# A change to a kernel

A Trainium2 kernel in raw Bass. Each change is traced through the code before it is run; then its result is given, and at the end why.

## The inputs

From the reference program:

~~~python
kernel_name = 'mk_adj_resnorm_d4_adj_r2_c87d3d'
~~~

The reference program's inputs, by name, type and shape:

~~~text
x: float32 [128, 64, 384]
adj: float32 [128, 64, 64]
L0_gnn_Wq: float32 [384, 384]
L0_gnn_Wk: float32 [384, 384]
L0_gnn_Wv: float32 [384, 384]
L0_gnn_bv: float32 [384]
L0_gnn_Wo: float32 [384, 384]
L0_gnn_bo: float32 [384]
L1_gnn_Wq: float32 [384, 384]
L1_gnn_bq: float32 [384]
L1_gnn_Wk: float32 [384, 384]
L1_gnn_bk: float32 [384]
L1_gnn_Wv: float32 [384, 384]
L1_gnn_bv: float32 [384]
L1_gnn_beta: float32 []
L2_gnn_Wl: float32 [2, 384, 384]
L2_gnn_bl: float32 [2, 384]
L2_gnn_Ws: float32 [2, 384, 384]
L2_gnn_bs: float32 [2, 384]
L2_gnn_Wr: float32 [2, 384, 384]
L2_gnn_br: float32 [2, 384]
L2_gnn_ln_w: float32 [2, 384]
L2_gnn_ln_b: float32 [2, 384]
L3_gnn_Wq: float32 [384, 384]
L3_gnn_Wk: float32 [384, 384]
L3_gnn_Wv: float32 [384, 384]
L3_gnn_bv: float32 [384]
L3_gnn_Wo: float32 [384, 384]
L3_gnn_bo: float32 [384]
~~~

## The kernel

This version passes the check below. Parts that the changes do not touch are left out, as marked.

~~~python
from contextlib import ExitStack
import concourse.bass as bass
from concourse import mybir
F32 = mybir.dt.float32
F32R = mybir.dt.float32r
ALU = mybir.AluOpType
ACT = mybir.ActivationFunctionType
AX = mybir.AxisListType
P = 128
NODES = 64
D = 384
KT = D // P
HEADS = 12
PAIRS = HEADS // 2
GPU = P // NODES
UNITS = 4
ROWS = P * UNITS
LN_EPS = 1e-5
LN_EPS_INNER = 1e-12
HEAD_STEP = 84
MASKED = -9000000000000000.0
SPLIT = ((0, 0), (1, 0), (0, 1))
def counted(value):
    return not isinstance(value, int) or value > 0
def inside(index, count):
    return not isinstance(index, int) or 0 <= index < count
def over_groups(eng, groups, group, peeled=1):
    pairs = groups // 2
    for par in range(2):
        group(par, 0, par)
    with eng.Fori(1, pairs - peeled) as pair:
        for par in range(2):
            group(pair * 2 + par, pair, par)
    for pair in range(pairs - peeled, pairs):
        for par in range(2):
            group(pair * 2 + par, pair, par)
def spread(src):
    return src.rearrange("(i k c) (a f) -> i a c k f", k=4 * UNITS, c=32, a=4)
def blocks(raw):
    return raw[:, :, :].rearrange("p t n -> p (t n)").rearrange("p (k f) -> p k f", f=D // 4)
class Shared:
    def __init__(self, nc, ctx, first_mat, first_rows):
        def sb(name, shape, dt=F32):
            return ctx.enter_context(nc.sbuf_tensor(name, shape, dt))
# ... lines 45 to 53 left out
        self.W = [sb(f"w{m}", [P, 2, KT, D], F32R) for m in range(4)]
        self.xa = [sb(f"xa{b}", [P, 4 * UNITS, D // 4]) for b in range(2)]
        self.xF = [sb(f"xF{b}", [P, KT, ROWS]) for b in range(2)]
        self.yo = [sb(f"yo{b}", [P, D]) for b in range(2)]
        self.s_out = [nc.alloc_semaphore(f"s_out{b}") for b in range(2)]
        self.xT = [sb(f"xT{b}", [P, 2, KT, ROWS], F32R) for b in range(2)]
        self.s_xa = [nc.alloc_semaphore(f"s_xa{b}") for b in range(2)]
        self.dve_turn, self.act_x, self.low_x, self.dve_wt, self.act_w, self.dve_w = (
            nc.alloc_semaphore(x) for x in ("dve_turn", "act_x", "low_x", "dve_wt", "act_w", "dve_w"))
        self.s_raw = [nc.alloc_semaphore(f"s_raw{m}") for m in range(4)]
        self.c_v2 = nc.alloc_semaphore("c_v2")
        self.loads = [0] * 4
        c_const = nc.alloc_semaphore("c_const")
        c_heads = nc.alloc_semaphore("c_heads")
        with nc.Block() as block:
            def first(queue, parts):
                for j in parts:
                    queue.dma_start(self.xa[0][32 * j:32 * j + 32, :, :], spread(first_rows)[0, j]).then_inc(self.s_xa[0], 16)
                self.load_matrix(queue, 0, first_mat, True, parts)
            @block.sync
            def _(sp):
                first(sp, (0, 1))
            @block.scalar
            def _(act):
                first(act, (2, 3))
            @block.gpsimd
            def _(pool):
                nc.gpsimd.memset(self.ones[:, :], 1.0).then_inc(c_const, 1)
                nc.gpsimd.memset(self.mhalf[:, :], -0.5).then_inc(c_const, 1)
                nc.gpsimd.memset(self.minus[:, :], -1.0).then_inc(c_const, 1)
                nc.gpsimd.memset(self.epst[:, :], LN_EPS).then_inc(c_const, 1)
                nc.gpsimd.memset(self.epsi[:, :], LN_EPS_INNER).then_inc(c_const, 1)
                pool.wait_ge(c_const, 5)
                nc.gpsimd.affine_select(out=self.ident[:, :], in_=self.ones[:, :], compare_op=ALU.is_equal, fill=0.0,
                                        base=0, pattern=[[-1, P]], channel_multiplier=1).then_inc(c_const, 1)
                nc.gpsimd.memset(self.even_odd[:, :], 0.0).then_inc(c_heads, 1)
                pool.wait_ge(c_heads, 1)
                for head in range(4):
                    nc.gpsimd.memset(self.even_odd[32 * head:32 * head + 32, head % 2:head % 2 + 1], 1.0).then_inc(c_heads, 1)
    def load_matrix(self, queue, m, mat, turned, parts=range(4)):
        if m == 3:
            queue.dma_start(self.raw[m][:, :, :], mat.rearrange("(t p) n -> p t n", p=P)).then_inc(self.s_raw[m], 16)
            self.loads[m] += 16
            return
        for a in parts:
            q = slice(32 * a, 32 * a + 32)
            if turned:
                part = mat.rearrange("(k c) (a f) -> a c k f", c=32, a=4)[a]
                queue.dma_start(blocks(self.raw[m])[q, :, :], part).then_inc(self.s_raw[m], 16)
            else:
                part = mat.rearrange("(a t r) n -> a r t n", a=4, r=32)[a]
                queue.dma_start(self.raw[m][q, :, :], part).then_inc(self.s_raw[m], 16)
            self.loads[m] += 16
    def load(self, sp, mats, turned, free=None):
        for m, mat in enumerate(mats):
            if free:
                free(m)
            self.load_matrix(sp, m, mat, turned)
class Feed:
    def __init__(self, k, src, mats, turned, W, turned_before, tiles_turned, tiles_split):
        self.k, self.src_x, self.mats, self.turned, self.W = k, spread(src), mats, turned, W
        self.rows_base, self.w_base, self.wt_base = KT * 16 * k, 3 * KT * k, 3 * KT * turned_before
        self.tiles_turned, self.tiles_split = tiles_turned, tiles_split
class Pass:
    def __init__(self, nc, ctx, tag):
        self.nc, self.ctx, self.tag, self.sems = nc, ctx, tag, []
    def sb(self, name, shape, dt=F32):
        return self.ctx.enter_context(self.nc.sbuf_tensor(f"{self.tag}_{name}", shape, dt))
    def ps(self, name, shape):
        return self.ctx.enter_context(self.nc.psum_tensor(f"{self.tag}_{name}", shape, F32))
    def sem(self, name):
        self.sems.append(self.nc.alloc_semaphore(f"{self.tag}_{name}"))
        return self.sems[-1]
def attention_pass(nc, tag, src, dst, adj, me, row_bias_cols, scale, wo, bv, bo, beta, edge_factor, groups,
                   shared, nxt):
    units = groups * UNITS
# ... lines 130 to 132 left out
    with ExitStack() as ctx:
        a = Pass(nc, ctx, tag)
        W = me.W
# ... lines 136 to 159 left out
        xr = [a.sb(f"xr{b}", [P, D]) for b in range(2)]
        res = [a.sb(f"res{b}", [P, D]) for b in range(2)]
        ln = [a.sb(f"ln{b}", [P, 12]) for b in range(2)]
        yo, s_out = shared.yo, shared.s_out
        out_base = 16 * (units // 2) * me.k
        ps_s = a.ps("ps_s", [P, 2 * 512])
        logits = ps_s[:, 8:8 + HEADS * HEAD_STEP].rearrange("p (h x) -> p h x", x=HEAD_STEP)
        ps_t = a.ps("ps_t", [P, 2 * 512])
        ps_o = a.ps("ps_o", [P, 512])
        ps_y = a.ps("ps_y", [P, 512])
# ... lines 170 to 172 left out
        pe_wo, act_wo, dve_wo = a.sem("pe_wo"), a.sem("act_wo"), a.sem("dve_wo")
# ... lines 174 to 183 left out
        pool_sub, pool_p, pool_ve, pool_rs, pool_v, pool_xr, pool_res = (
            a.sem(x) for x in ("pool_sub", "pool_p", "pool_ve", "pool_rs", "pool_v", "pool_xr", "pool_res"))
        n_small = 2 + (bo is not None) + (2 if row_bias_cols else 0) + (beta is not None)
        steps = 3 * KT
        AHEAD = (("q", 0), ("q", 1), ("q", 2), ("k", 0), ("k", 1), ("k", 2), ("v", 0), ("v", 1), ("v", 2), ("v", 3))
        BETWEEN = (((), (0,), (1,)), ((), (2,), (3,)), ((4,), (5,), (6,)), ((7,), (8,), (9,)))
        BANKS = (0, 1) * 5 if wo else (0, 1, 2, 0, 1, 2, 0, 1, 2, 1)
        def exists(i):
            return inside(i + 1, groups)
        def bank_of(pos):
            return (*ps_p, ps_y)[BANKS[pos]]
        def user_before(i, pos):
            bank = BANKS[pos]
            while True:
                pos -= 1
                if pos < 0:
                    i, pos = i - 1, pos + len(AHEAD)
                if BANKS[pos] == bank:
                    return i, AHEAD[pos]
        def w_bank(step):
            return (ps_s, ps_t)[step % 2][:, step % 4 // 2 * 512:step % 4 // 2 * 512 + 512]
        def next_bank(step):
            return (*ps_p, ps_y)[step % 3][:, :]
        def has_rows(g):
            return inside(g, groups + (2 if nxt else 0))
        block = ctx.enter_context(nc.Block())
        @block.sync
        def _(sp):
            def rows_in(g, gpar):
                if not has_rows(g):
                    return
                if counted(rb + KT * (g - 1)):
                    sp.wait_ge(dve_turn, rb + KT * (g - 1))
                for j in range(4):
                    part = nxt.src_x[g - groups, j] if isinstance(g, int) and g >= groups else me.src_x[g, j]
                    sp.dma_start(xa[gpar][32 * j:32 * j + 32, :, :], part).then_inc(s_xa[gpar], 16)
            for b in range(2):
                if out_base:
                    sp.wait_ge(s_out[b], out_base)
            if me.k == 0:
                shared.load_matrix(sp, 1, me.mats[1], True)
                rows_in(1, 1)
                shared.load_matrix(sp, 3, me.mats[3], False)
            sp.wait_ge(c_zero, 1)
            for odd in range(2):
                heads = bv.rearrange("(a h o d) -> a h o d", a=1, o=2, d=32)[:, :, odd, :]
                sp.dma_start(bvs[64 * odd:64 * odd + 64, :, 32 * odd:32 * odd + 32],
                             heads.to_broadcast([64, PAIRS, 32])).then_inc(s_small, 16)
# ... lines 232 to 241 left out
            def rows(n, i, s):
                if inside(n, units):
                    if counted(n - 1):
                        sp.wait_ge(dve_res if wo else pool_res, n - 1)
                    sp.dma_start(xr[s % 2][:, :], src_u[i, s]).then_inc(s_xr[s % 2], 16)
            def store(n, i, s):
                if inside(n, units):
                    sp.wait_ge(ready_y, n + 1)
                    sp.dma_start(dst_u[i, s], yo[s % 2][:, :]).then_inc(s_out[s % 2], 16)
            def group(i, pair, par):
                for s in range(UNITS):
                    n = i * UNITS + s
                    if s == 0 and inside(i + 1, groups):
                        if counted((i - 1) * UNITS + UNITS):
                            sp.wait_ge(dve_sc, (i - 1) * UNITS + UNITS)
                        sp.dma_start(edge[1 - par][:, :, :], adj_g[i + 1]).then_inc(s_edge[1 - par], 16)
                    if s == 2:
                        rows_in(i + 4, par)
                    rows(n - 1, *((i, s - 1) if s else (i - 1, UNITS - 1)))
                    store(n - 3, *((i, s - 3) if s == 3 else (i - 1, s + 1)))
            rows_in(2, 0)
            rows_in(3, 1)
            over_groups(sp, groups, group, 2)
            rows(units - 1, groups - 1, 3)
            store(units - 3, groups - 1, 1)
            store(units - 2, groups - 1, 2)
            store(units - 1, groups - 1, 3)
            if nxt is None:
                for b in range(2):
                    sp.wait_ge(s_out[b], out_base + 16 * (units // 2))
        @block.gpsimd
        def _(pool):
            def rstd(n, b):
                if inside(n, units):
                    pool.wait_ge(dve_mv, n + 1)
                    nc.gpsimd.tensor_tensor(ln[b][:, 8:9], ln[b][:, 7:8], epst[:, :], ALU.add).then_inc(pool_ve, 1)
                    pool.wait_ge(pool_ve, n + 1)
                    nc.gpsimd.tensor_tensor(ln[b][:, 9:10], ln[b][:, 8:9], mhalf[:, :], ALU.pow).then_inc(pool_rs, 1)
            def value_bias(n, par, s):
                pool.wait_ge(act_v, n + 1)
                got = v2[par][:, GPU * s:GPU * s + GPU, :, :]
                nc.gpsimd.tensor_tensor(got, got, bvs[:, :, :].unsqueeze(1).to_broadcast([P, GPU, PAIRS, 64]),
                                        ALU.add).then_inc(pool_v, 1)
            def output_bias(n, count, b):
                if not inside(n, units) or bo is None:
                    return
                pool.wait_ge(s_xr[b], 16 * (count + 1))
                nc.gpsimd.tensor_tensor(xr[b][:, :], xr[b][:, :], bos[:, :], ALU.add).then_inc(pool_xr, 1)
            def add_rows(n, count, b):
                if not inside(n, units):
                    return
                pool.wait_ge(s_xr[b], 16 * (count + 1))
                pool.wait_ge(dve_o, n + 1)
                if counted(n - 1):
                    pool.wait_ge(ready_y, n - 1)
                nc.gpsimd.tensor_tensor(res[b][:, :], scaled[b][:, :], xr[b][:, :], ALU.add).then_inc(pool_res, 1)
            def rows_low(g, gpar, t):
                if not has_rows(g) or isinstance(g, int) and KT * g + t < me.tiles_split:
                    return
                pool.wait_ge(act_x, rb + KT * g + t + 1)
                nc.gpsimd.tensor_tensor(xT[gpar][:, 1, t, :], xF[gpar][:, t, :], xT[gpar][:, 0, t, :].bitcast(F32),
                                        ALU.subtract).then_inc(low_x, 1)
# ... lines 304 to 336 left out
                else:
                    add_rows(n, n // 2, n % 2)
                rstd(n - 1, 1 - n % 2)
            rstd(units - 1, 1)
        @block.tensor
        def _(pe):
            def output_weights():
                pe.wait_ge(s_raw[3], loaded[3])
                for t in range(KT):
                    if t == 2:
                        pe.wait_ge(dve_wo, 1)
                    for o in range(KT):
                        last = nc.tensor.transpose((ps_o, ps_y)[t % 2][:, o * P:(o + 1) * P],
                                                   raw[3][:, o, t * P:(t + 1) * P], ident[:, :])
                    last.then_inc(pe_wo, 1)
            def ahead(i, par, pos):
                if not exists(i):
                    return
                bank = bank_of(pos)
                at, (kind, o) = user_before(i, pos)
                if kind == "v":
                    if counted(UNITS * (at + 1) + o + 1):
                        pe.wait_ge(act_v, UNITS * (at + 1) + o + 1)
                else:
                    if counted(6 * (at + 1) + (3 if kind == "k" else 0) + o + 1):
                        pe.wait_ge(act_qk, 6 * (at + 1) + (3 if kind == "k" else 0) + o + 1)
                kind, o = AHEAD[pos]
                pe.wait_ge(act_x, rb + KT * (i + 2))
                pe.wait_ge(low_x, rb + KT * (i + 2))
                rows = xT[1 - par]
                if kind == "v":
                    for c, (l, r) in enumerate(SPLIT):
                        for t in range(KT):
                            last = nc.tensor.matmul(bank[:, :D], rows[:, l, t, o * P:(o + 1) * P], W[2][:, r, t, :],
                                                    start=c + t == 0, stop=c == 2 and t == KT - 1)
                else:
                    m = "qk".index(kind)
                    for c, (l, r) in enumerate(SPLIT):
                        for t in range(KT):
                            last = nc.tensor.matmul(bank[:, :], W[m][:, l, t, o * P:(o + 1) * P], rows[:, r, t, :],
                                                    start=c + t == 0, stop=c == 2 and t == KT - 1)
                last.then_inc(pe_p, 1)
            def scores_may(n, i, s):
                if not inside(n, units):
                    return
                if s == 0:
                    pe.wait_ge(act_qk, 6 * (i + 1))
                if counted(n):
                    pe.wait_ge(dve_sc, n)
            def scores(n, par, s):
                for t in range(KT):
                    for g in range(GPU):
                        for r in range(2):
                            c, q = s * P + g * NODES, slice(64 * r, 64 * r + 64)
                            h = PAIRS * r + 2 * t
                            last = nc.tensor.matmul(logits[g * NODES:(g + 1) * NODES, h:h + 2, :NODES],
                                                    qT[par][q, t, c:c + NODES], k2[par][q, t, :, c:c + NODES],
                                                    start=True, stop=True)
                last.then_inc(pe_s, 1)
            def probs_T(n, b):
                if not inside(n, units):
                    return
                pe.wait_ge(pool_p if wo else act_e, n + 1)
                for h in range(PAIRS):
                    if h in (0, 4):
                        if counted(2 * n - 1 + (h == 4)):
                            pe.wait_ge(act_pT, 2 * n - 1 + (h == 4))
                    last = nc.tensor.transpose(ps_t[:, h * P:(h + 1) * P], pr[b][:, 2 * h:2 * h + 2, :], ident[:, :])
                    if h in (3, 5):
                        last.then_inc(pe_t, 1)
            def values(n, par, s):
                if not inside(n, units):
                    return
                pe.wait_ge(act_pT, 2 * (n + 1))
                pe.wait_ge(pool_v, n + 1)
                if wo:
                    if counted(n):
                        pe.wait_ge(act_o, n)
                    else:
                        pe.wait_ge(dve_wo, KT)
                if counted(n):
                    pe.wait_ge(dve_o, n)
                for t in range(KT):
                    for r in range(2):
                        for g in range(GPU):
# ... lines 422 to 427 left out
                            last = nc.tensor.matmul(ps_o[64 * r:64 * r + 64, t * P + g * NODES:t * P + (g + 1) * NODES],
                                                    v2[par][:, GPU * s + g, 2 * t + r, :],
                                                    pT[s % 2][:, KT * r + t, g * NODES:(g + 1) * NODES],
                                                    start=True, stop=True)
                last.then_inc(pe_o, 1)
            def output(n, b):
                if not inside(n, units) or not wo:
                    return
                pe.wait_ge(act_o, n + 1)
                if counted(n):
                    pe.wait_ge(dve_res, n)
                pe.wait_ge(dve_o, n + 1)
                for c, (l, r) in enumerate(SPLIT):
                    for t in range(KT):
                        last = nc.tensor.matmul(ps_y[:, :D], oT[b][:, l, t, :], W[3][:, r, t, :],
                                                start=c + t == 0, stop=c == 2 and t == KT - 1)
                last.then_inc(pe_y, 1)
# ... lines 445 to 452 left out
            def fill(i, par, s, c):
                for pos in BETWEEN[s][c]:
                    ahead(i, par, pos)
# ... lines 456 to 478 left out
        def _(act):
            def weight_high(feed, step, bank):
                m, t = divmod(step, KT)
                if feed.turned:
                    act.wait_ge(dve_wt, feed.wt_base + step + 1)
                else:
                    act.wait_ge(s_raw[m], (loaded if feed is me else shared.loads)[m])
                got = bank[:, :D] if feed.turned else raw[m][:, t, :]
                nc.scalar.activation(feed.W[m][:, 0, t, :], got, ACT.Copy).then_inc(act_w, 1)
            def output_weight_high(t):
                act.wait_ge(pe_wo, t + 1)
                nc.scalar.activation(W[3][:, 0, t, :], (ps_o, ps_y)[t % 2][:, :D], ACT.Copy).then_inc(act_wo, 1)
            def rows_high(g, gpar, t):
                if not has_rows(g) or isinstance(g, int) and KT * g + t < me.tiles_split:
                    return
                act.wait_ge(dve_turn, rb + KT * g + t + 1)
                if counted(g - 1):
                    act.wait_ge(pe_p, 10 * (g - 1))
                nc.scalar.activation(xT[gpar][:, 0, t, :], xF[gpar][:, t, :], ACT.Copy).then_inc(act_x, 1)
            def taken(g, gpar, idx, bank):
                act.wait_ge(pe_p, 10 * g + idx + 1)
# ... lines 500 to 528 left out
            def ahead(i, par, pos):
                if exists(i):
                    kind, o = AHEAD[pos]
                    taken(i + 1, 1 - par, {"q": 0, "k": 3, "v": 6}[kind] + o, bank_of(pos))
            def fill(i, par, s, c):
                for pos in BETWEEN[s][c]:
                    ahead(i, par, pos)
# ... lines 536 to 554 left out
            def probs_T(n, b):
                if not inside(n, units):
                    return
                for half, (lo, hi) in enumerate(((0, 4), (4, 6))):
                    act.wait_ge(pe_t, 2 * n + half + 1)
                    if counted(n - 1):
                        act.wait_ge(pe_o, n - 1)
                    nc.scalar.activation(pT[b][:, lo:hi, :], ps_t[:, lo * P:hi * P].rearrange("p (h q) -> p h q", q=P),
                                         ACT.Copy).then_inc(act_pT, 1)
            def exp(n, b):
                act.wait_ge(pool_sub, n + 1)
                nc.scalar.activation(pr[b][:, :, :], pr[b][:, :, :], ACT.Exp).then_inc(act_e, 1)
            def values(n, b):
                if not inside(n, units) or not wo:
                    return
                act.wait_ge(pe_o, n + 1)
                if counted(n - 1):
                    act.wait_ge(pe_y, n - 1)
                if counted(n - 1):
                    act.wait_ge(dve_o, n - 1)
                nc.scalar.activation(oT[b][:, 0, :, :], ps_o[:, :D].rearrange("p (t q) -> p t q", q=P),
                                     ACT.Copy).then_inc(act_o, 1)
            def normed(n, count, b):
                if not inside(n, units) or not wo:
                    return
                act.wait_ge(dve_mv, n + 1)
                nc.scalar.activation(ln[b][:, 10:11], ln[b][:, 6:7], ACT.Copy, scale=-1.0).then_inc(act_nm, 1)
                act.wait_ge(pool_rs, n + 1)
                act.wait_ge(act_nm, 2 * n + 1)
                nc.scalar.activation(ln[b][:, 11:12], ln[b][:, 10:11], ACT.Copy, scale=ln[b][:, 9:10]).then_inc(act_nm, 1)
                act.wait_ge(act_nm, 2 * n + 2)
                if counted(out_base + 16 * count):
                    act.wait_ge(s_out[b], out_base + 16 * count)
                nc.scalar.activation(yo[b][:, :], res[b][:, :], ACT.Identity, bias=ln[b][:, 11:12],
                                     scale=ln[b][:, 9:10]).then_inc(ready_y, 1)
# ... lines 590 to 617 left out
        def _(dve):
            nc.vector.memset(bvs[:, :, :], 0.0).then_inc(c_zero, 1)
            def weight_turned(feed, step, bank, banks):
                m, t = divmod(step, KT)
                if not feed.turned:
                    return
                dve.wait_ge(s_raw[m], (loaded if feed is me else shared.loads)[m])
                if step >= banks:
                    dve.wait_ge(dve_w, feed.w_base + step - banks + 1)
                nc.vector.transpose(bank[:, :D], blocks(raw[m])[:, :, 32 * t:32 * t + 32]).then_inc(dve_wt, 1)
            def weight_low(feed, step, bank):
                m, t = divmod(step, KT)
                dve.wait_ge(act_w, feed.w_base + step + 1)
                got = bank[:, :D] if feed.turned else raw[m][:, t, :]
                nc.vector.tensor_tensor(feed.W[m][:, 1, t, :], got, feed.W[m][:, 0, t, :].bitcast(F32),
                                        ALU.subtract).then_inc(dve_w, 1)
            def output_weight_low(t):
                dve.wait_ge(act_wo, t + 1)
                nc.vector.tensor_tensor(W[3][:, 1, t, :], (ps_o, ps_y)[t % 2][:, :D], W[3][:, 0, t, :].bitcast(F32),
                                        ALU.subtract).then_inc(dve_wo, 1)
            def rows_turned(g, gpar, t):
                if not has_rows(g) or isinstance(g, int) and KT * g + t < me.tiles_turned:
                    return
                dve.wait_ge(s_xa[gpar], 64 * (8 * me.k + gpair(g, gpar) + 1))
                if counted(rb + KT * (g - 2) + t + 1):
                    dve.wait_ge(act_x, rb + KT * (g - 2) + t + 1)
                    dve.wait_ge(low_x, rb + KT * (g - 2) + t + 1)
                nc.vector.transpose(xF[gpar][:, t, :], xa[gpar][:, :, 32 * t:32 * t + 32]).then_inc(dve_turn, 1)
            def gpair(g, gpar):
                return g // 2 if isinstance(g, int) else pi[0] + 1
            pi = [0]
            def edges(g, pair, gpar):
                if not inside(g, groups):
                    return
                dve.wait_ge(s_edge[gpar], 16 * (pair + 1))
                if beta is not None:
                    dve.wait_ge(dve_bias, g)
                    nc.vector.tensor_scalar(off[:, :, :], edge[gpar][:, :, :], 0.0, MASKED, ALU.is_le, ALU.mult).then_inc(dve_off, 1)
                    dve.wait_ge(dve_off, g + 1)
                    nc.vector.scalar_tensor_tensor(out=sbias[gpar][:, :, :], in0=edge[gpar][:, :, :], scalar=betas[:, 0:1],
                                                   in1=off[:, :, :], op0=ALU.mult, op1=ALU.add).then_inc(dve_bias, 1)
                else:
                    nc.vector.tensor_scalar(sbias[gpar][:, :, :], edge[gpar][:, :, :], edge_factor, 0.0, ALU.mult, ALU.add).then_inc(dve_bias, 1)
            def softmax_max(n, par, s):
                b = s % 2
# ... lines 663 to 674 left out
            def softmax_min(n, s):
                b = s % 2
                if wo:
                    nc.vector.tensor_reduce(st[b][:, 1, :], sc[b][:, :, :], AX.X, ALU.min).then_inc(dve_mn, 1)
# ... lines 679 to 729 left out
            def normed(n, count, b):
                if not inside(n, units) or wo:
                    return
                dve.wait_ge(pool_rs, n + 1)
                dve.wait_ge(dve_mv, n + 1)
                if counted(out_base + 16 * count):
                    dve.wait_ge(s_out[b], out_base + 16 * count)
                nc.vector.tensor_scalar(yo[b][:, :], res[b][:, :], ln[b][:, 6:7], ln[b][:, 9:10], ALU.subtract,
                                        ALU.mult).then_inc(ready_y, 1)
# ... lines 739 to 791 left out
def digcn_pass(nc, tag, dst, adj, me, row_biases, ln_scale, ln_shift, residual_src, groups, shared, nxt):
    units = groups * UNITS
    LEFT, RIGHT, SELF = range(3)
    adj_g = adj.rearrange("(i u p) k -> i p u k", u=UNITS, p=P)
    dst_n = dst.rearrange("(n p) d -> n p d", p=P)
    ends = residual_src is not None
    if ends:
        res_u = residual_src.rearrange("(i u p) d -> i u p d", u=UNITS, p=P)
    with ExitStack() as ctx:
        a = Pass(nc, ctx, tag)
        W = me.W
# ... lines 803 to 809 left out
        after = a.sb("after", [P, P])
        before = a.sb("before", [P, P])
# ... lines 812 to 824 left out
        aT = [a.sb(f"aT{b}", [P, UNITS, P]) for b in range(2)]
        hlr = [a.sb(f"hlr{b}", [P, GPU, D]) for b in range(2)]
        hs = [a.sb(f"hs{b}", [P, D]) for b in range(2)]
        c0 = [a.sb(f"c0{b}", [P, D]) for b in range(2)]
        c1 = [a.sb(f"c1{b}", [P, D]) for b in range(2)]
        c2 = [a.sb(f"c2{b}", [P, D]) for b in range(2)]
        ln = [a.sb(f"ln{b}", [P, 22]) for b in range(2)]
        xr = [a.sb(f"xr{b}", [P, D]) for b in range(2)]
        c3 = [a.sb(f"c3{b}", [P, D]) for b in range(2)]
        yo, s_out = shared.yo, shared.s_out
        out_base = 16 * (units // 2) * me.k
        ps_h = [a.ps(f"ps_h{m}", [P, 512]) for m in range(3)]
        ps_c = a.ps("ps_c", [P, 512])
        ps_u = a.ps("ps_u", [P, 512])
        ps_a = a.ps("ps_a", [P, 512])
        products_all = ps_u[:, :UNITS * NODES].rearrange("p (u c) -> p u c", u=UNITS)
        ps_gain = a.ps("ps_gain", [P, 512])
        ps_shift = a.ps("ps_shift", [P, 512])
        held = ps_gain[:, D:].rearrange("p (j c) -> p j c", j=2)
# ... lines 844 to 847 left out
        act_h, act_e, act_a, act_z, act_y = (
            a.sem(x) for x in ("act_h", "act_e", "act_a", "act_z", "act_y"))
# ... lines 850 to 852 left out
        dve_c, dve_bn, dve_mv, dve_g, dve_o, dve_bn2, dve_mv2 = (
            a.sem(x) for x in ("dve_c", "dve_bn", "dve_mv", "dve_g", "dve_o", "dve_bn2", "dve_mv2"))
        pool_h, pool_d, pool_pick, pool_ve, pool_rs, pool_res, pool_ve2, pool_rs2, pool_nb2 = (
            a.sem(x) for x in ("pool_h", "pool_d", "pool_pick", "pool_ve", "pool_rs", "pool_res", "pool_ve2", "pool_rs2",
                               "pool_nb2"))
# ... lines 858 to 862 left out
        def has_rows(g):
            return inside(g, groups + 2)
        UNIT_OF_STEP = (3, 4, 5, *range(units - 8, units - 2))
        def steps_at(i, s, later):
            if not isinstance(i, int):
                return ()
            return tuple(j for j, n in enumerate(UNIT_OF_STEP) if n + later == i * UNITS + s)
        block = ctx.enter_context(nc.Block())
        @block.sync
        def _(sp):
            def rows_in(g, gpar):
                if not has_rows(g):
                    return
                sp.wait_ge(dve_turn, rb + KT * (g - 1))
                for j in range(4):
                    part = nxt.src_x[g - groups, j] if isinstance(g, int) and g >= groups else me.src_x[g, j]
                    sp.dma_start(xa[gpar][32 * j:32 * j + 32, :, :], part).then_inc(s_xa[gpar], 16)
            sp.dma_start(edge[0][:, :, :], adj_g[0]).then_inc(s_edge[0], 16)
            for b in range(2):
                sp.wait_ge(s_out[b], out_base)
            sp.dma_start(own[:, :], row_biases[SELF].to_broadcast([P, D])).then_inc(s_small, 16)
            for g in range(GPU):
                for m in (LEFT, RIGHT):
                    half = (g + m) % 2
                    sp.dma_start(sides[half * NODES:(half + 1) * NODES, g, :],
                                 row_biases[m].to_broadcast([NODES, D])).then_inc(s_small, 16)
            sp.dma_start(wt[0][:, :], ln_scale.to_broadcast([P, D])).then_inc(s_small, 16)
            sp.dma_start(wt[1][:, :], ln_shift.to_broadcast([P, D])).then_inc(s_small, 16)
            rows_in(2, 0)
            shared.load(sp, nxt.mats, nxt.turned)
            def rows(n, i, s):
                if inside(n, units):
                    if counted(n - 1):
                        sp.wait_ge(pool_res, n - 1)
                    sp.dma_start(xr[s % 2][:, :], res_u[i, s]).then_inc(s_xr[s % 2], 16)
            def store(n, s):
                if inside(n, units):
                    sp.wait_ge(act_y, n + 1)
                    sp.dma_start(dst_n[n], yo[s % 2][:, :]).then_inc(s_out[s % 2], 16)
            def group(i, pair, par):
                for s in range(UNITS):
                    n = i * UNITS + s
                    if s == 1 and inside(i + 1, groups):
                        if counted(i):
                            sp.wait_ge(pool_d, i)
                        sp.dma_start(edge[1 - par][:, :, :], adj_g[i + 1]).then_inc(s_edge[1 - par], 16)
                    if s == 1:
                        rows_in(i + 3, 1 - par)
                    if ends:
                        rows(n - 1, *((i, s - 1) if s else (i - 1, UNITS - 1)))
                    store(n - 4, s)
            over_groups(sp, groups, group, 2)
            if ends:
                rows(units - 1, groups - 1, 3)
            store(units - 4, 0)
            store(units - 3, 1)
            store(units - 2, 2)
            store(units - 1, 3)
        @block.gpsimd
        def _(pool):
# ... lines 923 to 949 left out
            def gpair(g, gpar):
                return g // 2 if isinstance(g, int) else pi[0] + (1 if gpar == 0 else 0)
            pi = [0]
            def rstd(n, b, eps, at, ready, ve, rs):
                if inside(n, units):
                    pool.wait_ge(ready, n + 1)
                    nc.gpsimd.tensor_tensor(ln[b][:, at + 2:at + 3], ln[b][:, at + 1:at + 2], eps[:, :], ALU.add).then_inc(ve, 1)
                    pool.wait_ge(ve, n + 1)
                    nc.gpsimd.tensor_tensor(ln[b][:, at + 3:at + 4], ln[b][:, at + 2:at + 3], mhalf[:, :], ALU.pow).then_inc(rs, 1)
            def outer_norm(n, b):
                if inside(n, units) and ends:
                    rstd(n, b, epst, 17, dve_mv2, pool_ve2, pool_rs2)
                    nc.gpsimd.tensor_tensor(ln[b][:, 21:22], ln[b][:, 17:18], minus[:, :], ALU.mult).then_inc(pool_nb2, 1)
                    pool.wait_ge(pool_rs2, n + 1)
                    pool.wait_ge(pool_nb2, 2 * n + 1)
                    nc.gpsimd.tensor_tensor(ln[b][:, 21:22], ln[b][:, 21:22], ln[b][:, 20:21], ALU.mult).then_inc(pool_nb2, 1)
            def inner_norm(n, b):
                rstd(n, b, epsi, 6, dve_mv, pool_ve, pool_rs)
            def add_rows(n, count, b):
                if inside(n, units) and ends:
                    pool.wait_ge(s_xr[b], 16 * (count + 1))
                    pool.wait_ge(act_z, n + 1)
                    nc.gpsimd.tensor_tensor(c3[b][:, :], c3[b][:, :], xr[b][:, :], ALU.add).then_inc(pool_res, 1)
            def rows_low(g, gpar, tiles=range(KT)):
                if not has_rows(g):
                    return
                for t in tiles:
                    if isinstance(g, int) and KT * g + t < me.tiles_split:
                        continue
                    pool.wait_ge(act_x, rb + KT * g + t + 1)
                    nc.gpsimd.tensor_tensor(hT[gpar][:, 1, t, :], hF[gpar][:, t, :], hT[gpar][:, 0, t, :].bitcast(F32),
                                            ALU.subtract).then_inc(pool_x, 1)
            def side_biases(n, b):
                pool.wait_ge(act_h, taken * n + 2)
                pool.wait_ge(s_small, 16 * n_small)
                nc.gpsimd.tensor_tensor(hlr[b][:, :, :], hlr[b][:, :, :], sides[:, :, :], ALU.add).then_inc(pool_h, 1)
            rows_low(0, 0)
            for step in range(1, 3):
# ... lines 988 to 1005 left out
                        attention(i + 1, 1 - par, 2)
            over_groups(pool, groups, group)
            outer_norm(units - 4, 0)
            add_rows(units - 3, units // 2 - 2, 1)
            inner_norm(units - 1, 1)
            add_rows(units - 2, units // 2 - 1, 0)
            outer_norm(units - 3, 1)
            add_rows(units - 1, units // 2 - 1, 1)
            outer_norm(units - 2, 0)
            outer_norm(units - 1, 1)
        @block.tensor
        def _(pe):
            def products(g, gpar):
                if not inside(g, groups):
                    return
                pe.wait_ge(dve_turn, rb + KT * (g + 1))
                if counted(g):
                    pe.wait_ge(dve_u, g)
                for u in range(UNITS):
                    for t in range(KT):
                        for b in range(GPU):
                            q = slice(u * P + b * NODES, u * P + (b + 1) * NODES)
                            last = nc.tensor.matmul(ps_u[b * NODES:(b + 1) * NODES, u * NODES:(u + 1) * NODES],
                                                    hF[gpar][:, t, q], hF[gpar][:, t, q], start=t == 0, stop=t == KT - 1)
                last.then_inc(pe_u, 1)
            def attention_T(g):
                if not inside(g, groups):
                    return
                pe.wait_ge(dve_wide, g + 1)
                if counted(g):
                    pe.wait_ge(act_a, g)
                for u in range(UNITS):
                    last = nc.tensor.transpose(ps_a[:, u * P:(u + 1) * P], wide[:, u, :, :], ident[:, :])
                last.then_inc(pe_a, 1)
            def project(n, i, gpar, s, m):
                if s == 0 and m == LEFT:
# ... lines 1042 to 1055 left out
            def context(n, gpar, s):
                if not inside(n, units):
                    return
                pe.wait_ge(pool_h, n + 1)
                if counted(ga[0]):
                    pe.wait_ge(act_a, ga[0])
                if counted(n):
                    pe.wait_ge(dve_c, n)
                for g in range(GPU):
                    q = slice(g * NODES, (g + 1) * NODES)
                    last = nc.tensor.matmul(ps_c[q, :D], aT[gpar][:, s, q], hlr[s % 2][:, g, :], start=True, stop=True)
                last.then_inc(pe_c, 1)
# ... lines 1068 to 1088 left out
        def _(act):
            def weight_high(step):
                m, t = divmod(step, KT)
                act.wait_ge(dve_wt, nxt.wt_base + step + 1)
                nc.scalar.activation(nxt.W[m][:, 0, t, :], wt[step % 3][:, :], ACT.Copy).then_inc(act_w, 1)
            def rows_high(g, gpar, t):
                if not has_rows(g) or isinstance(g, int) and KT * g + t < me.tiles_split:
                    return
                act.wait_ge(dve_turn, rb + KT * g + t + 1)
                if counted(g - 1):
                    act.wait_ge(pe_h, 3 * UNITS * (g - 1))
                nc.scalar.activation(hT[gpar][:, 0, t, :], hF[gpar][:, t, :], ACT.Copy).then_inc(act_x, 1)
            def attention(g, gpar, step):
                if not inside(g, groups):
                    return
                if step == 1:
                    act.wait_ge(dve_u, g + 1)
                    if counted(g):
                        act.wait_ge(pool_d, g)
                    nc.scalar.activation(u2[:, :, :], u1[:, :, :], ACT.Exp, scale=float(D) ** -0.5).then_inc(act_e, 1)
                else:
                    act.wait_ge(pe_a, g + 1)
                    nc.scalar.activation(aT[gpar][:, :, :], ps_a[:, :].rearrange("p (u q) -> p u q", u=UNITS),
                                         ACT.Copy).then_inc(act_a, 1)
            def left_right(n, b, m):
                act.wait_ge(pe_h, 3 * n + m + 1)
                if counted(n - 1):
                    act.wait_ge(pe_c, n - 1)
                for g in range(GPU):
                    half = (g + m) % 2
                    i = nc.scalar.activation(hlr[b][half * NODES:(half + 1) * NODES, g, :],
                                             ps_h[m][g * NODES:(g + 1) * NODES, :D], ACT.Copy)
                i.then_inc(act_h, 1)
            def relu(n, count, b):
                if not inside(n, units):
                    return
                act.wait_ge(dve_o, n + 1)
                if ends:
                    if counted(n - 1):
                        act.wait_ge(act_y, n - 1)
                    nc.scalar.activation(c3[b][:, :], c2[b][:, :], ACT.Relu).then_inc(act_z, 1)
                else:
                    if counted(out_base + 16 * count):
                        act.wait_ge(s_out[b], out_base + 16 * count)
                    nc.scalar.activation(yo[b][:, :], c2[b][:, :], ACT.Relu).then_inc(act_y, 1)
            def normed(n, count, b):
                if inside(n, units) and ends:
                    act.wait_ge(pool_nb2, 2 * (n + 1))
                    if counted(out_base + 16 * count):
                        act.wait_ge(s_out[b], out_base + 16 * count)
                    nc.scalar.activation(yo[b][:, :], c3[b][:, :], ACT.Identity, bias=ln[b][:, 21:22],
                                         scale=ln[b][:, 20:21]).then_inc(act_y, 1)
            for t in range(KT):
                rows_high(0, 0, t)
            attention(0, 0, 1)
            def group(i, pair, par):
                for s in range(UNITS):
                    n, b = i * UNITS + s, s % 2
                    left_right(n, b, LEFT)
                    if s == 0:
# ... lines 1149 to 1155 left out
                    for step in steps_at(i, s, 1):
                        weight_high(step)
                    normed(n - 4, pair * 4 + 2 * par + s // 2 - 2, b)
                    relu(n - 2, pair * 4 + 2 * par + s // 2 - 1, b)
                    if s == 0:
                        attention(i, par, 2)
            over_groups(act, groups, group)
            normed(units - 4, units // 2 - 2, 0)
            relu(units - 2, units // 2 - 1, 0)
            normed(units - 3, units // 2 - 2, 1)
            relu(units - 1, units // 2 - 1, 1)
            for n in (units - 2, units - 1):
                normed(n, units // 2 - 1, n % 2)
        @block.vector
        def _(dve):
            def weight_turned(step):
                m, t = divmod(step, KT)
                dve.wait_ge(s_raw[m], shared.loads[m])
                if step >= 3:
                    dve.wait_ge(dve_w, nxt.w_base + step - 2)
                nc.vector.transpose(wt[step % 3][:, :], blocks(raw[m])[:, :, 32 * t:32 * t + 32]).then_inc(dve_wt, 1)
            def weight_low(step):
                m, t = divmod(step, KT)
                dve.wait_ge(act_w, nxt.w_base + step + 1)
                nc.vector.tensor_tensor(nxt.W[m][:, 1, t, :], wt[step % 3][:, :], nxt.W[m][:, 0, t, :].bitcast(F32),
                                        ALU.subtract).then_inc(dve_w, 1)
            def rows_turned(g, gpar, t):
                if not has_rows(g) or isinstance(g, int) and KT * g + t < me.tiles_turned:
                    return
                dve.wait_ge(s_xa[gpar], 64 * (8 * me.k + gpair(g, gpar) + 1))
                if counted(g - 1):
                    dve.wait_ge(pe_u, g - 1)
                dve.wait_ge(act_x, rb + KT * (g - 2) + t + 1)
                dve.wait_ge(pool_x, rb + KT * (g - 2) + t + 1)
                nc.vector.transpose(hF[gpar][:, t, :], xa[gpar][:, :, 32 * t:32 * t + 32]).then_inc(dve_turn, 1)
            def gpair(g, gpar):
                return g // 2 if isinstance(g, int) else pi[0] + 1
# ... lines 1193 to 1230 left out
            def itself(n, b):
                if not inside(n, units):
                    return
                dve.wait_ge(pe_h, 3 * n + 3)
                nc.vector.tensor_tensor(hs[b][:, :], ps_h[SELF][:, :D], own[:, :], ALU.add).then_inc(dve_s, 1)
            def context(n, g, gpar, s):
                if not inside(n, units):
# ... lines 1238 to 1242 left out
                nc.vector.scalar_tensor_tensor(out=c0[b][:, :], in0=hs[b][:, :], scalar=diag[gpar][:, s:s + 1],
                                               in1=ps_c[:, :D], op0=ALU.mult, op1=ALU.add).then_inc(dve_c, 1)
                dve.wait_ge(dve_c, n + 1)
                nc.vector.bn_stats(ln[b][:, 0:6], c0[b][:, :]).then_inc(dve_bn, 1)
                dve.wait_ge(s_small, 16)
                dve.wait_ge(dve_bn, n + 1)
                nc.vector.bn_aggr(ln[b][:, 6:8], ln[b][:, 0:6]).then_inc(dve_mv, 1)
            def inner_norm(n, b):
                if not inside(n, units):
                    return
                dve.wait_ge(dve_mv, n + 1)
                nc.vector.scalar_tensor_tensor(out=c1[b][:, :], in0=c0[b][:, :], scalar=ln[b][:, 6:7], in1=ps_gain[:, :D],
                                               op0=ALU.subtract, op1=ALU.mult).then_inc(dve_g, 1)
                dve.wait_ge(dve_g, n + 1)
                dve.wait_ge(pool_rs, n + 1)
                if counted(n - 1):
                    dve.wait_ge(act_z if ends else act_y, n - 1)
                nc.vector.scalar_tensor_tensor(out=c2[b][:, :], in0=c1[b][:, :], scalar=ln[b][:, 9:10], in1=ps_shift[:, :D],
                                               op0=ALU.mult, op1=ALU.add).then_inc(dve_o, 1)
            def outer_stats(n, b):
                if not inside(n, units) or not ends:
                    return
                dve.wait_ge(pool_res, n + 1)
                nc.vector.bn_stats(ln[b][:, 11:17], c3[b][:, :]).then_inc(dve_bn2, 1)
                dve.wait_ge(s_small, 16)
                dve.wait_ge(dve_bn2, n + 1)
                nc.vector.bn_aggr(ln[b][:, 17:19], ln[b][:, 11:17]).then_inc(dve_mv2, 1)
            dve.wait_ge(c_mask, masks)
            nc.vector.tensor_copy(held, halves[:, :, :]).then_inc(c_held, 1)
            dve.wait_ge(c_held, 1)
            for step in range(5):
                attention(0, 0, step)
            dve.wait_ge(s_small, 16 * n_small)
# ... lines 1276 to 1311 left out
def graph_layers(nc, ins, out):
    def flat(name):
        return ins[name].rearrange("b n d -> (b n) d")
    x, adj = flat("x"), flat("adj")
    groups = x.shape[0] // ROWS
    kept = [nc.dram_tensor(f"rows{k}", (x.shape[0], D), F32, kind="Internal").ap() for k in range(4)]
# ... lines 1318 to 1334 left out
    feeds[3].W = [between.enter_context(nc.sbuf_tensor(f"second{m}", [P, 2, KT, D], F32R)) for m in range(3)]
# ... lines 1336 to 1343 left out
_INS = (["x", "adj"] + [f"L0_gnn_{k}" for k in ("Wq", "Wk", "Wv", "bv", "Wo", "bo")]
# ... lines 1345 to 1347 left out
def kernel(**inputs):
# ... lines 1349 to 1353 left out
    for name in _INS:
# ... lines 1355 to 1358 left out
        ins[name] = nc.dram_tensor(f"in_{name}", a.shape, mybir.dt.from_np(a.dtype), kind="ExternalInput").ap()
    out = nc.dram_tensor("out", tuple(inputs["x"].shape), F32, kind="ExternalOutput").ap()
# ... lines 1361 to 1363 left out
~~~

## The check

Each version is built for the chip and then run in the instruction-level simulator with its race detector on. The run must end, and the outputs must be finite and agree with the reference within bounds. A version can fail by a data race, a semaphore race, a deadlock, NaN or inf, wrong values, a read of memory that it has not written, or a refusal by the build. The simulator fills memory that was never written with NaN and refuses most reads of bytes that still belong to an earlier tile.

## Change 1, to the kernel above

~~~diff
--- before.py
+++ after.py
@@ -217,9 +217,6 @@
                 for j in range(4):
                     part = nxt.src_x[g - groups, j] if isinstance(g, int) and g >= groups else me.src_x[g, j]
                     sp.dma_start(xa[gpar][32 * j:32 * j + 32, :, :], part).then_inc(s_xa[gpar], 16)
-            for b in range(2):
-                if out_base:
-                    sp.wait_ge(s_out[b], out_base)
             if me.k == 0:
                 shared.load_matrix(sp, 1, me.mats[1], True)
                 rows_in(1, 1)
@@ -259,6 +256,9 @@
                         rows_in(i + 4, par)
                     rows(n - 1, *((i, s - 1) if s else (i - 1, UNITS - 1)))
                     store(n - 3, *((i, s - 3) if s == 3 else (i - 1, s + 1)))
+            for b in range(2):
+                if out_base:
+                    sp.wait_ge(s_out[b], out_base)
             rows_in(2, 0)
             rows_in(3, 1)
             over_groups(sp, groups, group, 2)
@@ -343,10 +343,8 @@
             def output_weights():
                 pe.wait_ge(s_raw[3], loaded[3])
                 for t in range(KT):
-                    if t == 2:
-                        pe.wait_ge(dve_wo, 1)
                     for o in range(KT):
-                        last = nc.tensor.transpose((ps_o, ps_y)[t % 2][:, o * P:(o + 1) * P],
+                        last = nc.tensor.transpose((ps_o, ps_y, ps_t)[t][:, o * P:(o + 1) * P],
                                                    raw[3][:, o, t * P:(t + 1) * P], ident[:, :])
                     last.then_inc(pe_wo, 1)
             def ahead(i, par, pos):
@@ -397,6 +395,8 @@
                 if not inside(n, units):
                     return
                 pe.wait_ge(pool_p if wo else act_e, n + 1)
+                if wo and isinstance(n, int) and n == 0:
+                    pe.wait_ge(dve_wo, KT)
                 for h in range(PAIRS):
                     if h in (0, 4):
                         if counted(2 * n - 1 + (h == 4)):
@@ -487,7 +487,7 @@
                 nc.scalar.activation(feed.W[m][:, 0, t, :], got, ACT.Copy).then_inc(act_w, 1)
             def output_weight_high(t):
                 act.wait_ge(pe_wo, t + 1)
-                nc.scalar.activation(W[3][:, 0, t, :], (ps_o, ps_y)[t % 2][:, :D], ACT.Copy).then_inc(act_wo, 1)
+                nc.scalar.activation(W[3][:, 0, t, :], (ps_o, ps_y, ps_t)[t][:, :D], ACT.Copy).then_inc(act_wo, 1)
             def rows_high(g, gpar, t):
                 if not has_rows(g) or isinstance(g, int) and KT * g + t < me.tiles_split:
                     return
@@ -633,7 +633,7 @@
                                         ALU.subtract).then_inc(dve_w, 1)
             def output_weight_low(t):
                 dve.wait_ge(act_wo, t + 1)
-                nc.vector.tensor_tensor(W[3][:, 1, t, :], (ps_o, ps_y)[t % 2][:, :D], W[3][:, 0, t, :].bitcast(F32),
+                nc.vector.tensor_tensor(W[3][:, 1, t, :], (ps_o, ps_y, ps_t)[t][:, :D], W[3][:, 0, t, :].bitcast(F32),
                                         ALU.subtract).then_inc(dve_wo, 1)
             def rows_turned(g, gpar, t):
                 if not has_rows(g) or isinstance(g, int) and KT * g + t < me.tiles_turned:
@@ -831,6 +831,8 @@
         ln = [a.sb(f"ln{b}", [P, 22]) for b in range(2)]
         xr = [a.sb(f"xr{b}", [P, D]) for b in range(2)]
         c3 = [a.sb(f"c3{b}", [P, D]) for b in range(2)]
+        def outer(n, b):
+            return c1[b] if isinstance(n, int) and n == units - 1 else c3[b]
         yo, s_out = shared.yo, shared.s_out
         out_base = 16 * (units // 2) * me.k
         ps_h = [a.ps(f"ps_h{m}", [P, 512]) for m in range(3)]
@@ -878,8 +880,6 @@
                     part = nxt.src_x[g - groups, j] if isinstance(g, int) and g >= groups else me.src_x[g, j]
                     sp.dma_start(xa[gpar][32 * j:32 * j + 32, :, :], part).then_inc(s_xa[gpar], 16)
             sp.dma_start(edge[0][:, :, :], adj_g[0]).then_inc(s_edge[0], 16)
-            for b in range(2):
-                sp.wait_ge(s_out[b], out_base)
             sp.dma_start(own[:, :], row_biases[SELF].to_broadcast([P, D])).then_inc(s_small, 16)
             for g in range(GPU):
                 for m in (LEFT, RIGHT):
@@ -888,6 +888,8 @@
                                  row_biases[m].to_broadcast([NODES, D])).then_inc(s_small, 16)
             sp.dma_start(wt[0][:, :], ln_scale.to_broadcast([P, D])).then_inc(s_small, 16)
             sp.dma_start(wt[1][:, :], ln_shift.to_broadcast([P, D])).then_inc(s_small, 16)
+            for b in range(2):
+                sp.wait_ge(s_out[b], out_base)
             rows_in(2, 0)
             shared.load(sp, nxt.mats, nxt.turned)
             def rows(n, i, s):
@@ -969,7 +971,7 @@
                 if inside(n, units) and ends:
                     pool.wait_ge(s_xr[b], 16 * (count + 1))
                     pool.wait_ge(act_z, n + 1)
-                    nc.gpsimd.tensor_tensor(c3[b][:, :], c3[b][:, :], xr[b][:, :], ALU.add).then_inc(pool_res, 1)
+                    nc.gpsimd.tensor_tensor(outer(n, b)[:, :], outer(n, b)[:, :], xr[b][:, :], ALU.add).then_inc(pool_res, 1)
             def rows_low(g, gpar, tiles=range(KT)):
                 if not has_rows(g):
                     return
@@ -1012,6 +1014,8 @@
             outer_norm(units - 3, 1)
             add_rows(units - 1, units // 2 - 1, 1)
             outer_norm(units - 2, 0)
+            if ends:
+                pool.wait_ge(act_y, units - 2)
             outer_norm(units - 1, 1)
         @block.tensor
         def _(pe):
@@ -1124,9 +1128,9 @@
                     return
                 act.wait_ge(dve_o, n + 1)
                 if ends:
-                    if counted(n - 1):
+                    if counted(n - 1) and outer(n, b) is c3[b]:
                         act.wait_ge(act_y, n - 1)
-                    nc.scalar.activation(c3[b][:, :], c2[b][:, :], ACT.Relu).then_inc(act_z, 1)
+                    nc.scalar.activation(outer(n, b)[:, :], c2[b][:, :], ACT.Relu).then_inc(act_z, 1)
                 else:
                     if counted(out_base + 16 * count):
                         act.wait_ge(s_out[b], out_base + 16 * count)
@@ -1136,7 +1140,7 @@
                     act.wait_ge(pool_nb2, 2 * (n + 1))
                     if counted(out_base + 16 * count):
                         act.wait_ge(s_out[b], out_base + 16 * count)
-                    nc.scalar.activation(yo[b][:, :], c3[b][:, :], ACT.Identity, bias=ln[b][:, 21:22],
+                    nc.scalar.activation(yo[b][:, :], outer(n, b)[:, :], ACT.Identity, bias=ln[b][:, 21:22],
                                          scale=ln[b][:, 20:21]).then_inc(act_y, 1)
             for t in range(KT):
                 rows_high(0, 0, t)
@@ -1162,8 +1166,8 @@
             over_groups(act, groups, group)
             normed(units - 4, units // 2 - 2, 0)
             relu(units - 2, units // 2 - 1, 0)
+            relu(units - 1, units // 2 - 1, 1)
             normed(units - 3, units // 2 - 2, 1)
-            relu(units - 1, units // 2 - 1, 1)
             for n in (units - 2, units - 1):
                 normed(n, units // 2 - 1, n % 2)
         @block.vector
@@ -1263,7 +1267,7 @@
                 if not inside(n, units) or not ends:
                     return
                 dve.wait_ge(pool_res, n + 1)
-                nc.vector.bn_stats(ln[b][:, 11:17], c3[b][:, :]).then_inc(dve_bn2, 1)
+                nc.vector.bn_stats(ln[b][:, 11:17], outer(n, b)[:, :]).then_inc(dve_bn2, 1)
                 dve.wait_ge(s_small, 16)
                 dve.wait_ge(dve_bn2, n + 1)
                 nc.vector.bn_aggr(ln[b][:, 17:19], ln[b][:, 11:17]).then_inc(dve_mv2, 1)
~~~

### Trace

**Step 1. The diff, hunk by hunk.**
- Attention `sync`: the two waits `sp.wait_ge(s_out[b], out_base)` move from the top to just before `rows_in(2, 0)`.
- Attention PE `output_weights`: t = 2 targets `ps_t` columns 0..383 instead of `ps_o`; `pe.wait_ge(dve_wo, 1)` goes.
- Attention PE `probs_T`: adds `pe.wait_ge(dve_wo, KT)` at n == 0.
- `output_weight_high` and `output_weight_low`: read the same tuple `(ps_o, ps_y, ps_t)[t]`.
- Digcn: new `outer(n, b)`, giving `c1[b]` for n == units-1 and `c3[b]` otherwise.
- Digcn `sync`: the `s_out` waits move after the small loads, before `rows_in(2, 0)`.
- `add_rows`, `relu`, `normed`, `outer_stats`: use `outer`; `relu` drops its `act_y` wait for the last unit.
- Pool tail: `pool.wait_ge(act_y, units - 2)` before `outer_norm(units - 1, 1)`.
- ACT tail: `relu(units - 1)` now precedes `normed(units - 3)`.

**Step 2. Attention `s_out` wait.** Question: does a read of the previous pass's DRAM rows now precede the wait? The `rows_in(1, 1)` in front belongs to `me.k == 0`, where `out_base` is 0 and the source is the input. The printed small loads read `bv`, an input. `rows_in(2, 0)`, `rows_in(3, 1)` and `xr` through `rows(...)` in `group` all come after the wait on the same queue. Stores of this pass come later too, so `out_base` can be met only by the previous pass's stores. The stores read `yo`, which is shared and not reallocated. ACT and DVE guard their writes to `yo` with their own `s_out` waits. Lines 232 to 241 are left out. On the printed lines, the wait stands before every dependent read.

**Step 3. Digcn `s_out` wait.** The loads now in front write `own`, `sides`, `wt[0]` and `wt[1]` from `row_biases`, `ln_scale` and `ln_shift`. None is a row tensor written by a pass. The row loads, `shared.load` and the residual `xr` reads stay behind the wait. This closes.

**Step 4. `ps_t` shape and banks.** `ps_t` is [128, 1024] fp32, two 2 KiB banks. Columns 0..383 lie in bank 0, one transpose per 128 columns, fp32 in and out. ACT and DVE read `[:, :D]`, the same 384 columns. DVE's subtraction has one PSUM input, `W[3]` being SBUF. The three values of t now have three distinct banks, so the removed `dve_wo >= 1`, which kept t = 2 off `ps_o` until t = 0 was read, has nothing to guard there.

**Step 5. Does `probs_T(0)` overwrite t = 2 too early?** It writes `ps_t` columns 0..767. The new wait needs `dve_wo` = 3, reached after `output_weight_low(2)`, which itself waits `act_wo` = 3. Both readers are done. n = 0 is an int because `over_groups` calls `group(0, 0, 0)` in Python. For n >= 1, PE has already passed the wait. `values(0)` keeps its own wait for `ps_o`, and `output(0)` follows it for `ps_y`. Scores use `ps_s`, a different tensor.

**Step 6. Could the earlier wait deadlock?** `dve_wo` = 3 needs `pe_wo` = 3, posted by `output_weights`, whose only remaining wait is on `raw[3]`. ACT placing `output_weight_high(2)` behind its own `probs_T(0)` would form a cycle. The calls are left out. No printed wait of the weight chain depends on `pe_t`.

**Step 7. Earlier users of `ps_t` bank 0.** `w_bank` gives steps 1 and 5 to `ps_t[:, 0:512]`; steps 3 and 7 take its second bank. If PE wrote t = 2 before step 5 was read (`dve_w` = 6), it would be a race, and the removed wait may once have ordered this through DVE. Step 5 is the last tile of `W[1]`, the k weights. PE cannot project k of group 0 without the low part of that tile, so a call after that projection is ordered. `output_weights` waits on `raw[3]`, which `sync` loads after `raw[1]` and `rows_in(1, 1)`; the call is left out. This stays a residual risk, without a printed fault.

**Step 8. Is `c1[1]` free for the last ReLU?** With units = u, u-1 is odd, so b = 1. DVE's `inner_norm(u-1)` writes `c1[1]`, waits `dve_g`, reads it into `c2[1]`, and posts `dve_o` = u. `relu(u-1)` waits `dve_o >= u` before writing `c1[1]`, so both the write and the read are over. The dropped `act_y >= u-2` guarded `c3[1]`, which `relu` no longer writes for that unit. The shape [P, D] is the same.

**Step 9. Do all users agree on the buffer?** `relu(u-1)`, `add_rows(u-1)` and `normed(u-1)` sit in tails with int n. In the last peeled group `relu(n - 2)` reaches only u-3, giving `c3`. `outer_stats` uses the same function; its tail call is left out. Inside `Fori` n is not an int and is never u-1.

**Step 10. ACT order.** Now: normed(u-4), relu(u-2), relu(u-1), normed(u-3), normed(u-2), normed(u-1). `relu(u-2)` waits `act_y >= u-3`, posted by normed(u-4). `relu(u-1)` needs `inner_norm(u-1)`: `pool_rs` = u, issued by Pool before `outer_norm(u-3)`, and `act_z >= u-2`, from relu(u-3). Neither depends on normed(u-3). The printed DVE tail functions wait on `act_z` when `ends`, not on `act_y`. `act_z` and `act_y` still count units in order.

**Step 11. `ln[1]` under the new overlap.** normed(u-3) reads columns 20 and 21. Pool's `outer_norm(u-1)` rewrites 19 to 21; the new wait `act_y >= u-2` is exactly normed(u-3)'s completion. DVE's `outer_stats(u-1)` writes 11 to 18, of which Pool's `outer_norm(u-3)` reads 17 and 18. That function waits on `pool_rs2` and `pool_nb2` before its last operation, which reads only 20 and 21, and `add_rows(u-1)`, whose `pool_res` = u releases DVE, is issued later. So those reads finished first.

**Step 12. Does the Pool wait cycle?** normed(u-3) needs `pool_nb2` = 2(u-2), posted by `outer_norm(u-3)` before Pool's new wait, and `s_out[1]` from the store of u-5, which waits only on `act_y` = u-4. The relu(u-1) in front needs nothing later from Pool. No cycle forms.

**Step 13. Weighing.** The riskiest access is PE's write of `ps_t` bank 0. Its later side is closed by `pe.wait_ge(dve_wo, KT)` in `probs_T`; its earlier side rests on the unprinted order after the k weights. The tail changes close on `dve_o` and the added `act_y` wait. The forecast is a pass, with a data race on `ps_t` as the main alternative.

Verdict before the run: it passes the check (chance of passing: 80 in 100).

### Result

The version passed the check. It also gave the right result on a Trainium2 chip.

## Why change 1 passed

A near version failed with a data race:

~~~text
RaceCondition: Single-core race (core 0)
WRITE(l21_ln1) without proper synchronization with prior op READ(l21_ln1) which is Activation instruction #2457, but this WRITE is only synchronized with Activation instructions through #2456.
Prior Instruction I-14778 : ACT Activation wait:S[s_out1]>=2016 out=[dt.float32@yo1_set:[[384, 128], [1, 384]]] in=[dt.float32@l21_c31_set:[[384, 128], [1, 384]], dt.float32@l21_ln1_set+21:[[22, 128], [1, 1]], dt.float32@l21_ln1_set+20:[[22, 128], [1, 1]], 0] func=ActivationFunctionType.Identity  update:S[l21_act_y]++1
[cut]
~~~

From that version to this one:

~~~diff
--- before.py
+++ after.py
@@ -1015,4 +1015,6 @@
             add_rows(units - 1, units // 2 - 1, 1)
             outer_norm(units - 2, 0)
+            if ends:
+                pool.wait_ge(act_y, units - 2)
             outer_norm(units - 1, 1)
         @block.tensor
~~~

The weakest place is the ACT tail, where `relu(units - 1, ...)` now precedes `normed(units - 3, ...)`. Both `normed(units - 3)` and Pool's `outer_norm(units - 1, 1)` use `ln[1]`: the first reads columns 20 and 21, the second writes 19, 20 and 21.

In the kernel before change 1 ACT issued the norm first. The later ReLU's `act_z`, on which Pool's `add_rows(units - 1, ...)` waits before `outer_norm(units - 1, 1)`, carried its completion to Pool. After the swap this wait proves ACT progress only up to the ReLU. `pool.wait_ge(act_y, units - 2)` restores the order, because `normed(units - 3)` posts exactly that count.

The near version lacks only this wait. Its message names the read: instruction #2457, `yo1`, `c31`, `ln1+21`, `ln1+20`, waiting for `s_out1` at 2016. With 64 units and k = 3 that is 1536 + 16 * 30, the value for `normed(units - 3)`. #2456 is likely `relu(units - 1)`. The writer is not named; it is likely Pool's `outer_norm(units - 1, 1)`, since a wait on Pool's queue cured the race.

The deciding rule comes from the message: a write is not synchronised with another engine's earlier read by a wait that reaches only the instruction before that read. Reusing `c1[1]` holds because `dve_o` follows DVE's last read of it.

The trace in hindsight. Step 11 decided it: it found the `ln[1]` overlap and closed it with `act_y >= u-2`, the count that `normed(u-3)` posts; the near version's race confirms that this wait is needed. Step 12 correctly found no cycle through the new wait. Steps 2, 6, 7 and 9 rested partly on left-out lines. Step 7's doubt, PE writing `ps_t` bank 0 before weight step 5 is read, is settled for the checker by the pass; the protecting lines are not printed. The result on the chip was right too, which does not by itself prove that order.

To carry over. When two instructions of one engine are swapped in a tail, check which semaphore of the later one had also vouched for the earlier one's reads, including small statistics columns that another engine rewrites.
